# A change to a kernel

A Trainium2 kernel in raw Bass. Each change is traced through the code before it is run; then its result is given, and at the end why.

## The inputs

From the reference program:

~~~python
kernel_name = 'mk_gps_d2_gnn_r16_c5dbf4'
~~~

The reference program's inputs, by name, type and shape:

~~~text
x: float32 [625, 512]
src: int32 [20625]
dst: int32 [20625]
edge_attr_20: float32 [20625, 20]
edge_attr_4: float32 [20625, 4]
edge_weight: float32 [20625]
L0_gnn_W_l: float32 [512, 512]
L0_gnn_W_r: float32 [512, 512]
L0_gnn_b: float32 [512]
L0_mix_W_qkv: float32 [1536, 512]
L0_mix_W_proj: float32 [512, 512]
L0_mix_b_proj: float32 [512]
L0_ffn_r_w1: float32 [512, 128]
L0_ffn_r_b1: float32 [128]
L0_ffn_r_w2: float32 [128, 3]
L0_ffn_r_b2: float32 [3]
L0_ffn_wq0: float32 [512, 512]
L0_ffn_wk0: float32 [512, 512]
L0_ffn_wv0: float32 [512, 512]
L0_ffn_wo0: float32 [512, 512]
L0_ffn_wq1: float32 [512, 512]
L0_ffn_wk1: float32 [512, 256]
L0_ffn_wv1: float32 [512, 256]
L0_ffn_wo1: float32 [512, 512]
L0_ffn_wq2: float32 [512, 512]
L0_ffn_wk2: float32 [512, 64]
L0_ffn_wv2: float32 [512, 64]
L0_ffn_wo2: float32 [512, 512]
L1_gnn_w_in2f_s: float32 [128, 32]
L1_gnn_w_in2f_v: float32 [128, 32]
L1_gnn_W1: float32 [20, 32]
L1_gnn_b1: float32 [32]
L1_gnn_W2: float32 [32, 192]
L1_gnn_b2: float32 [192]
L1_gnn_w_f2o1_s: float32 [64, 128]
L1_gnn_w_f2o1_v: float32 [64, 128]
L1_gnn_w_f2o2_s: float32 [128, 128]
L1_gnn_w_f2o2_v: float32 [128, 128]
L1_mix_Wq: float32 [512, 512]
L1_mix_bq: float32 [512]
L1_mix_Wk: float32 [512, 512]
L1_mix_bk: float32 [512]
L1_mix_Wv: float32 [512, 512]
L1_mix_bv: float32 [512]
L1_mix_Wp: float32 [512, 512]
L1_mix_bp: float32 [512]
L1_ffn_positions: float32 [128, 512]
L1_ffn_scales: float32 [128]
L1_ffn_value_weight: float32 [128, 512, 512]
L1_ffn_out_W: float32 [512, 512]
L1_ffn_out_b: float32 [512]
~~~

## The kernel

This version passes the check below. Parts that the changes do not touch are left out, as marked.

~~~python
import concourse.bass as bass
import concourse.mybir as mybir
from contextlib import ExitStack
F32 = mybir.dt.float32
F32R = mybir.dt.float32r
BF16 = mybir.dt.bfloat16
F16 = mybir.dt.float16
I32 = mybir.dt.int32
ALU = mybir.AluOpType
ACT = mybir.ActivationFunctionType
AX = mybir.AxisListType
N = 625
D = 512
P = 125
T = N // P
K = D // 128
NT = 628
HN = NT // 2
E = 20625
ET = E // P
CH = 15
NCH = ET // CH
COUNT_CHUNKS = 2
COUNTS = -(-NCH // COUNT_CHUNKS)
COUNT_BANKS = 6
F_FIRST = 1
HALF = 313
FIELD = 4096.0
ROUND = 1.5 * 2.0 ** 35
CENTRE = FIELD / 2 - 1
GROUPS = 3
GT = 56
FT = 4
FSTEPS = GT // FT
FPAIRS = FSTEPS // 2
HALVES = 2 * FSTEPS
ROW_PARTS = (slice(0, 112), slice(112, P))
LANDED = 16 * len(ROW_PARTS)
F_CONSTS = 16 * 4 * GROUPS + 2 * LANDED
EDGE_STEPS = 7
HOT_S = 3
R = 20
F = 32
EB = 5
NB = CH // EB
HOT_V = EB - HOT_S
RING = 5
IS3 = 3.0 ** -0.5
ANCHORS = 128
DUOS = ANCHORS // 2
OPERANDS = 7
B11, T1, T2, B22, T3, B21, T4 = range(OPERANDS)
GROUPS_AFTER = (3, 6, 8, 11, 13, 16, 18)
DUO_GROUPS = 18
DUO_READS = 17
HEADS = 8
DH = D // HEADS
PAIRS = HEADS // 2
EPS = 1e-5
VW = 2 * DH + 2
TILES = [(0, 1), (2, 3), (4,)]
CONTEXT = [("num", 0)]
# ... lines 63 to 65 left out
CONTEXT_AND_ROWS = CONTEXT[:-1] + [("proj", 0)] + CONTEXT[-1:] + [("proj", 1), ("proj", 2)]
UNITS = [(s, i) for s, n in (
# ... lines 68 to 70 left out
LAG = 2
UNITS += [("mean", 0), ("hidden", 0), ("logits", 0)] + [(s, i) for s, n in (("xt1", T), ("q1", K), ("k1", K), ("v1", 3)) for i in range(n)]
ITEMS = HEADS * T
def attention_steps(i):
    done = i - LAG
    return (i if i < ITEMS else None, done // T - 1 if done > 0 and done % T == 0 else None,
            done if 0 <= done < ITEMS else None)
ATTENTION = []
# ... lines 79 to 89 left out
BY_SCALAR = {"score", "ov1"}
SPLIT = {"xt0", "xwl", "q0", "k0", "v0", "kv0", "ct0", "xt1", "q1", "k1", "v1", "probT", "attn",
         "xt2", "k2", "v2", "qT2", "kv2", "ct2", "xt3", "outT"}
WEIGHTS = [("L0_gnn_W_l", ("xwl", 2)), ("L0_q", ("q0", K - 1)), ("L0_gnn_W_r", ("xwr", 2)),
           ("L0_k", ("k0", 2)), ("L0_v", ("v0", 2)), ("L0_proj", ("proj0", 2)),
           ("F_q", ("q1", K - 1)), ("F_k", ("k1", K - 1)), ("F_v", ("v1", 2)), ("F_o", ("proj1", 2)),
           ("L1_q", ("q2", 2)), ("L1_k", ("k2", 2)), ("L1_v", ("v2", 2)), ("L1_p", ("proj2", 2)),
           ("out_W", ("final", 2))]
NUMBER = {u: n for n, u in enumerate(UNITS)}
WEIGHT = {n: i for i, (n, _) in enumerate(WEIGHTS)}
SIDE = (0, 0, 1, 0, 1, 0, 0, 1, 0, 1, 0, 1, 0, 1, 0)
LOADS = [SIDE[:w + 1].count(SIDE[w]) for w in range(len(WEIGHTS))]
SHARER = [max((e for e in range(w) if SIDE[e] == SIDE[w]), default=None) for w in range(len(WEIGHTS))]
BESIDE_FILTERS = [("xwl", t) for t in range(T)] + [("deg", t) for t in range(T)] + [("agg", t) for t in range(T)]
HALVES_AFTER = (2, 4, 6, 9, 11, 12, 13, 14, 15, 16, 19, 22, 25, 28, 28)
SLOT = {u: n % 4 for n, u in enumerate(UNITS)}
for n in range(NUMBER[("xwl", 0)], NUMBER[("agg", 2)] + 1):
    SLOT[UNITS[n]] = 3 - (n - NUMBER[("xwl", 0)]) % 2
SLOT_USER = {u: max((e for e in range(n) if SLOT[UNITS[e]] == SLOT[u]), default=None) for n, u in enumerate(UNITS)}
def unit_ending(stage, t):
    if stage == "deg":
        return ("deg", 0) if t == T - 1 else None
    for m, tiles in enumerate(TILES):
        if t == tiles[-1]:
            return stage, m
    return None
def halves_beside(n):
    return range(HALVES_AFTER[n - 1] if n else 0, HALVES_AFTER[n])
def steps_freed(n):
    return [h // 2 + 2 for h in halves_beside(n) if h % 2 and h // 2 + 2 < FSTEPS]
def drains(unit):
    mine = unit[0] in BY_SCALAR
    return sum((u[0] in BY_SCALAR) == mine for u in UNITS[:NUMBER[unit] + 1])
def splits(unit):
    return sum(u[0] in SPLIT for u in UNITS[:NUMBER[unit] + 1])
def count_end(m):
    return min(COUNT_CHUNKS * (m + 1), NCH) - 1
def count_bank(n):
    return n % COUNT_BANKS
def tile_columns(t):
    return slice(t * P, (t + 1) * P)
def halves(buf):
    return buf.rearrange("p (h n) -> p h n", h=2)
def build(nc, A, out):
    with ExitStack() as ctx:
        def sb(name, shape, dt, scope=ctx):
            return scope.enter_context(nc.sbuf_tensor(name, shape, dt))
        def sem(name):
            return ctx.enter_context(nc.semaphore(name))
        X = sb("X", [P, T, D], F32)
        with ExitStack() as s:
            keys_low_a = sb("keys_low_a", [128, HEADS // 2, NT], F32R, s)
        XN = sb("XN", [P, T, D], F32)
# ... lines 143 to 157 left out
            hTh = sb("hTh", [GROUPS * F + 1, 2, FT * P], F32R, s)
        with ExitStack() as s:
            RAW = sb("RAW", [128, 2, 2, K, D], F32, s)
            TS = sb("TS", [128, 4, 2, D], F32, s)
        with ExitStack() as s:
            sb("below_gat", [128, 3, K, D], F32, s)
            gatW = sb("gatW", [P, 3, CH, 128], F32, s)
        Wraw, Wh, Wl = ([None, None] for _ in range(3))
        for i in (1, 0):
            Wraw[i], Wh[i], Wl[i] = sb(f"Wraw{i}", [128, K, D], F32), sb(f"Wh{i}", [128, K, D], F32R), sb(f"Wl{i}", [128, K, D], F32R)
        rows = sb("rows", [P, 4, D], F32)
        ident = sb("ident", [128, 128], F32)
        ones = sb("ones", [128, 64], F32)
        onesr = sb("onesr", [128, 64], F32R)
        stats = sb("stats", [P, T, 6], F32)
        meanvar = sb("meanvar", [P, T, 2], F32)
        rstd = sb("rstd", [P, T], F32)
        rdeg = sb("rdeg", [P, T], F32)
        rden = sb("rden", [P, T, HEADS], F32)
# ... lines 177 to 195 left out
        srcF = sb("srcF", [P, ET], F32)
        dstI = sb("dstI", [P, ET], I32)
        iota16 = sb("iota16", [P, NT], F16)
        PS = ctx.enter_context(nc.psum_tensor("PS", [128, 8, 512], F32))
        with ExitStack() as area:
            with ExitStack() as s:
                hotS = sb("hotS", [P, 2, CH, N + 1], BF16, s)
                hotD = sb("hotD", [P, 2, CH, HALF + 1], BF16, s)
                dstMod = sb("dstMod", [P, ET], F32, s)
                dstWeight = sb("dstWeight", [P, ET], F32, s)
# ... lines 206 to 211 left out
                AT = sb("AT", [P, T, 2, HALF], F32, s)
# ... lines 213 to 224 left out
                XWl = sb("XWl", [P, T, D], F32R, s)
                sb("above_XW", [P, 2 * T * PAIRS * (VW - 2 * DH)], F32, s)
                QTh = sb("QTh", [128, K, NT], F32R, s)
                QTl = sb("QTl", [128, K, NT], F32R, s)
                sig = sb("sig", [P, T, D], F32, s)
                full = sb("full", [128, 3, 1024], F32, s)
                KVh = sb("KVh", [128, PAIRS, VW], F32R, s)
                KVl = sb("KVl", [128, PAIRS, VW], F32R, s)
        with ExitStack() as s:
            KEh = sb("KEh", [P, T, D], F32R, s)
            KEl = sb("KEl", [P, T, D], F32R, s)
        with ExitStack() as s:
            OTh = sb("OTh", [128, K, NT], F32R, s)
            OTl = sb("OTl", [128, K, NT], F32R, s)
        with ExitStack() as s:
            queries_both = sb("queries_both", [128, HEADS, NT], F32R, s)
            keys_high = sb("keys_high", [128, HEADS, NT], F32R, s)
            VFh = sb("VFh", [P, T, D], F32R, s)
            VFl = sb("VFl", [P, T, D], F32R, s)
# ... lines 244 to 247 left out
        with ExitStack() as s:
# ... lines 249 to 252 left out
            QS = sb("QS", [P, T, D], F32, s)
# ... lines 254 to 279 left out
        with ExitStack() as late:
# ... lines 281 to 288 left out
            XF = sb("XF", [128, K, 4 * P], F32, late)
            SF = sb("SF", [128, 4, 2, 2 * P], F32, late)
# ... lines 291 to 305 left out
        filters = nc.dram_tensor("filters", (P, GROUPS * GT, 128), F32, kind="Internal").ap()
        nodes = nc.dram_tensor("nodes", (N, 128), F32, kind="Internal").ap()
# ... lines 308 to 314 left out
        consts_ready = sem("consts_ready")
        vector_step = sem("vector_step")
        filled = sem("filled")
        drained_v = sem("drained_v")
        drained_s = sem("drained_s")
        value_ready = sem("value_ready")
        upper_ready = sem("upper_ready")
        var_ready = sem("var_ready")
        std_ready = sem("std_ready")
        xn_ready = sem("xn_ready")
        ids_ready = sem("ids_ready")
        hot_ready = sem("hot_ready")
        counted = sem("counted")
        copied = sem("copied")
        added = sem("added")
        at_upper = sem("at_upper")
        at_ready = sem("at_ready")
        at_final = sem("at_final")
        raised = sem("raised")
        lowered = sem("lowered")
        sig_ready = sem("sig_ready")
        x_bias = sem("x_bias")
# ... lines 337 to 410 left out
        def slot(unit):
            return PS[:, 2 * SLOT[unit]:2 * SLOT[unit] + 2, :]
        def score_row(unit):
            return slot(unit)[0:P].rearrange("p b n -> p (b n)")[:, 512 - HN:512 - HN + NT]
        def keys_low(head):
            return (keys_low_a if head < HEADS // 2 else keys_low_b)[:, head % (HEADS // 2)]
        def name_of(w):
            return WEIGHTS[w][0]
        def for_chunks(eng, body):
            body(0, 0, 0)
            with eng.Fori(0, (NCH - 3) // 2) as i:
                body(2 * i + 1, 1, i)
                body(2 * i + 2, 0, i + 1)
            body(NCH - 2, 1, NCH // 2 - 1)
            body(NCH - 1, 0, NCH // 2)
        def pair_behind(c):
            return c - F_FIRST if 0 <= c - F_FIRST < FPAIRS else None
        def for_duos(eng, body):
            body(0, 0, 0)
            body(1, 1, 0)
            with eng.Fori(0, DUOS // 2 - 2) as i:
                body(2 * i + 2, 0, i + 1)
                body(2 * i + 3, 1, i + 1)
            body(DUOS - 2, 0, DUOS // 2 - 1)
            body(DUOS - 1, 1, DUOS // 2 - 1)
        def last_duo(m):
            return isinstance(m, int) and m == DUOS - 1
        def operand_source(j, parity):
            raw = RAW[:, parity]
            if j in (B11, B21):
                return raw[:, 0, 0:2] if j == B11 else raw[:, 0, 2:4]
            if j == B22:
                return raw[:, 1, 2:4]
            return TS[:, (T1, T2, T3, T4).index(j)]
        def pair_blocks(bank_pair):
            return bank_pair[:, :, 0:PAIRS // 2 * VW].rearrange("p b (i n) -> p b i n", n=VW)
        def in_banks(blocks):
            return blocks.rearrange("p (b i) n -> p b i n", b=2)
        def by_pair(tile_rows):
            return tile_rows.rearrange("p t (r n) -> p t r n", r=PAIRS)
        def count_fields(m, s):
            if m == 0:
                return AT[:, s]
            return fields_a[:, s] if s < 2 else fields_b[:, s - 2]
        def before(n, limit):
            return isinstance(n, int) and n < limit
        def wait_drained(eng, unit):
            eng.wait_ge(drained_s if unit[0] in BY_SCALAR else drained_v, drains(unit))
        def move_rows(eng, dst, src, done):
            for r in ROW_PARTS:
                eng.dma_start(dst[r], src[r]).then_inc(done, 16)
        def radial_load(eng, c, i):
            eng.dma_start(radial[:, i], A["radial"][:, bass.ds(c, 1), :].rearrange("g a n -> g (a n)")).then_inc(radial_loaded[i], 16)
# ... lines 464 to 482 left out
            def load_weight(w):
                name = name_of(w)
                if name[:2] == "F_":
                    src = A["ffn"][bass.ds(option, 1), "qkvo".index(name[2])].rearrange("a (k p) n -> p (a k) n", p=128)
                else:
                    src = A[name].rearrange("(k p) n -> p k n", p=128)
                sp.dma_start(Wraw[SIDE[w]][:], src).then_inc(w_loaded[SIDE[w]], 16)
# ... lines 490 to 525 left out
            def fil_load(c, parity):
                move_rows(sp, fil[:, parity], filters[:, bass.ds(c * CH, CH), :], fil_loaded[parity])
            fil_load(0, 0)
            def v_load(m, parity):
                src = A["values"][bass.ds(2 * m, 2)].rearrange("a (p k) e -> p a k e", k=K)
                sp.dma_start(RAW[:, parity], src).then_inc(v_loaded[parity], 16)
# ... lines 532 to 544 left out
            def duo_loads(m, parity, _):
                if before(m, DUOS - 2) or not isinstance(m, int):
                    sp.wait_ge(op_lower, OPERANDS * (m + 1))
                    v_load(m + 2, parity)
# ... lines 549 to 557 left out
        def _(pool):
# ... lines 559 to 568 left out
            g.affine_select(out=ident[:], in_=ident[:], compare_op=ALU.not_equal, fill=1.0, base=0,
                            pattern=[[-1, 128]], channel_multiplier=1).then_inc(consts_ready, 1)
            g.tensor_copy(iota16[:], iotaI[:]).then_inc(consts_ready, 1)
            def split_weight(w):
                if w == WEIGHT["out_W"]:
                    pool.wait_ge(w_loaded[SIDE[w]], 16 * LOADS[w])
                    g.tensor_copy(Wh[SIDE[w]][:], Wraw[SIDE[w]][:]).then_inc(w_rounded, 1)
                pool.wait_ge(w_rounded, w + 1)
                g.tensor_tensor(Wl[SIDE[w]][:], Wraw[SIDE[w]][:], Wh[SIDE[w]][:].bitcast(F32), ALU.subtract).then_inc(w_split, 1)
            g.memset(W1d[:], 0.0).then_inc(f_zeroed, 1)
            g.memset(W2d[:], 0.0).then_inc(f_zeroed, 1)
# ... lines 580 to 586 left out
            g.tensor_tensor(W2l[:], W2d[:], W2h[:].bitcast(F32), ALU.subtract).then_inc(f_inputs, 1)
            pool.wait_ge(hot_ready, NCH)
            split_weight(0)
            pool.wait_ge(f_padded, 1)
# ... lines 591 to 599 left out
            for w in range(2, WEIGHT["F_v"] + 1):
                if w == 4:
                    pool.wait_ge(x_bias, 1)
                    for m, tiles in enumerate(TILES):
                        j = slice(tiles[0], tiles[-1] + 1)
                        pool.wait_ge(sig_ready, m + 1)
                        g.tensor_tensor(XN[:, j], XN[:, j], sig[:, j], ALU.mult).then_inc(silu_step, 1)
                        pool.wait_ge(silu_step, m + 1)
                        g.tensor_tensor(X[:, j], X[:, j], XN[:, j], ALU.add).then_inc(x_silu, 1)
                split_weight(w)
            split_weight(WEIGHT["F_o"])
# ... lines 611 to 620 left out
            def gather(t):
                c, u = t // CH, t % CH
                if u == 0 and c == 2:
                    pool.wait_ge(filled, NUMBER[("v2", 2)] + 1)
                if u % EB == 0 and c >= RING:
                    pool.wait_ge(edge_step, EDGE_STEPS * (NB * (c - RING) + u // EB + 1))
                g.indirect_dma_start(gats[c % RING][:, u, :], None, nodes,
                                     bass.IndirectOffsetOnAxis(ap=dstI[:, t:t + 1], axis=0)).then_inc(gathered[c % RING][u // EB], 16)
            pool.wait_ge(nodes_stored, LANDED)
            pool.wait_ge(edges_loaded, 2 * LANDED)
# ... lines 631 to 635 left out
            g.tensor_tensor(X[:], X[:], rows[:, 1:2, :].to_broadcast([P, T, D]), ALU.add).then_inc(x_bias2, 1)
            pool.wait_ge(edge_step, EDGE_STEPS * NB * (NCH - 1))
            pool.wait_ge(v_loaded[0], 16)
            raw = RAW[:, 0]
# ... lines 640 to 653 left out
            def operand_lowers(m, parity, _):
                for j in range(OPERANDS):
                    pool.wait_ge(op_upper, OPERANDS * m + j + 1)
                    g.tensor_tensor(OPl[:, j], operand_source(j, parity), OPh[:, j].bitcast(F32), ALU.subtract).then_inc(op_lower, 1)
                if before(m, 1):
                    pool.wait_ge(xn_ready, 4 * T)
                    pool.wait_ge(rows3_loaded, LANDED)
                    g.tensor_tensor(X[:], X[:], rows[:, 2:3, :].to_broadcast([P, T, D]), ALU.add).then_inc(x_bias3, 1)
# ... lines 662 to 664 left out
        def _(act):
            a = nc.scalar
            def layer_std(n):
                act.wait_ge(var_ready, n + 1)
                a.activation(rstd[:], meanvar[:, :, 1], ACT.Sqrt, bias=epsc[:, 0:1]).then_inc(std_ready, 1)
            def upper(unit, dst, src, scale=1.0):
                a.activation(dst, src, ACT.Copy, scale=scale).then_inc(upper_ready, 1)
            def wait_filled(unit):
                act.wait_ge(filled, NUMBER[unit] + 1)
            def weight_upper(w):
                act.wait_ge(w_loaded[SIDE[w]], 16 * LOADS[w])
                if SHARER[w] is not None:
                    wait_filled(WEIGHTS[SHARER[w]][1])
                a.activation(Wh[SIDE[w]][:], Wraw[SIDE[w]][:], ACT.Copy).then_inc(w_rounded, 1)
            def transposed_upper(stage):
                for j in range(T):
                    u = (stage, j)
                    wait_filled(u)
                    upper(u, XTh[:, :, tile_columns(j)], slot(u)[:, 0, 0:K * P].rearrange("p (k n) -> p k n", k=K))
            act.wait_ge(consts_ready, 2)
            layer_std(0)
            transposed_upper("xt0")
            def softplus(j):
                for i in range(2):
                    n = 2 * j + i
                    act.wait_ge(f_first, n + 1)
                    if n == 0:
                        act.wait_ge(f_consts, F_CONSTS)
                    if j > 0:
                        act.wait_ge(f_hidden, n - 1)
                    z = PS[0:GROUPS * F, 6 + i, 0:FT * P]
                    a.activation(soft[:, i], z, ACT.Abs, bias=b1c[:, 0:1]).then_inc(f_abs, 1)
                    a.activation(hidden_h[:, n], z, ACT.Relu, bias=b1c[:, 0:1]).then_inc(f_relu, 1)
                    if j < FPAIRS - 1:
                        radial_load(act, n + 2, i)
                for i in range(2):
                    act.wait_ge(f_abs, 2 * j + i + 1)
                    a.activation(soft[:, i], soft[:, i], ACT.Exp, scale=-1.0).then_inc(f_exp, 1)
                for i in range(2):
                    act.wait_ge(f_exp, 2 * j + i + 1)
                    act.wait_ge(f_relu, 2 * j + i + 1)
                    a.activation(soft[:, i], soft[:, i], ACT.Ln, scale=0.5, bias=halfc[0:GROUPS * F, 0:1]).then_inc(f_ln, 1)
            for c in range(NCH):
                m = c // COUNT_CHUNKS
                if c == count_end(m):
                    for s in range(T):
                        n = T * m + s
                        act.wait_ge(counted, T * c + s + 1)
                        if m >= 2:
                            act.wait_ge(added, n - T + 1)
                        f = count_fields(m, s)
                        a.activation(f[:, 0, :], PS[0:P, count_bank(n), 0:HALF], ACT.Identity, bias=roundc[:, 1:2]).then_inc(copied, 1)
                        act.wait_ge(copied, n + 1)
                        a.activation(f[:, 1, :], f[:, 0, :], ACT.Identity, bias=roundc[:, 0:1]).then_inc(raised, 1)
                if c == NCH - 2:
                    weight_upper(0)
# ... lines 721 to 723 left out
            def hidden_upper(n):
                act.wait_ge(f_hidden, n + 1)
                if n >= 2:
                    act.wait_ge(f_second, 2 * n - 2)
                a.activation(hTh[0:GROUPS * F, n % 2], hidden_h[:, n], ACT.Copy).then_inc(f_upper, 1)
            hidden_upper(0)
            hidden_upper(1)
            for n, (stage, t) in enumerate(BESIDE_FILTERS):
# ... lines 732 to 738 left out
                if n == 1:
                    act.wait_ge(at_final, 1)
                    a.activation(ATh[:, :, 0:2 * HALF], AT[:].rearrange("p t h n -> p t (h n)"), ACT.Copy).then_inc(at_upper, 1)
                if (stage, t) == ("deg", 0):
                    weight_upper(1)
            n_full = [0]
            def upper_of_full(unit, dst, view, buf=full):
                src = view(buf[:, n_full[0] % 3])
                n_full[0] += 1
                act.wait_ge(value_ready, n_full[0])
                upper(unit, dst, src)
            def blocks_upper(stage, kvh, zeroed):
                u = ("kv" + stage, 0)
                wait_filled(u)
                act.wait_ge(zeroed, 2)
                for h, o in enumerate((0, DH)):
                    parts = pair_blocks(slot(u)[o:o + DH])
                    a.activation(in_banks(kvh[o:o + DH, :, o:o + DH]), parts[:, :, :, o:o + DH], ACT.Copy)
                    last = a.activation(in_banks(kvh[o:o + DH, :, 2 * DH + h:2 * DH + h + 1]), parts[:, :, :, 2 * DH:2 * DH + 1], ACT.Copy)
                last.then_inc(upper_ready, 1)
            def context_upper(stage, dst):
                for j in range(T):
                    u = ("ct" + stage, j)
                    wait_filled(u)
                    upper(u, dst[:, :, tile_columns(j)], slot(u)[:, 0, 0:K * P].rearrange("p (k n) -> p k n", k=K))
# ... lines 764 to 771 left out
            for m, tiles in enumerate(TILES):
                j = slice(tiles[0], tiles[-1] + 1)
                wait_drained(act, ("xwr", m))
                a.activation(sig[:, j], XN[:, j], ACT.Sigmoid).then_inc(sig_ready, 1)
            weight_upper(4)
            for m, tiles in enumerate(TILES):
# ... lines 778 to 834 left out
            def exponentials(stage, m, n, tiles):
                act.wait_ge(z_ready, n + 1)
                b = full2[0:P, n % 3, 0:len(tiles) * D]
                a.activation(b, b, ACT.Exp).then_inc(e_ready, 1)
# ... lines 839 to 866 left out
            def rounds(c, parity, _):
                for b in range(NB):
# ... lines 869 to 875 left out
                    for i in range(HOT_S):
                        a.activation(distance[:, i], iota16[:], ACT.Abs,
                                     bias=negsrc[:, bass.ds(c * CH + b * EB + HOT_V + i, 1)]).then_inc(distance_ready, 1)
                    for i in range(HOT_S):
                        act.wait_ge(distance_ready, HOT_S * n + i + 1)
                        a.activation(hotE[:, q, HOT_V + i, :], distance[:, i], ACT.Relu, bias=ones[0:P, 0:1], scale=-1.0).then_inc(hot_s, 1)
            for_chunks(act, rounds)
            u = ("os1", 0)
            wait_filled(u)
            a.activation(halves(absT[:]), slot(u)[:, :, 0:HN], ACT.Abs, scale=0.125).then_inc(s_abs, 1)
            act.wait_ge(s_abs, 1)
            a.activation(absT[:], absT[:], ACT.Exp, scale=-1.0).then_inc(s_exp, 1)
            act.wait_ge(s_exp, 1)
            a.activation(absT[:], absT[:], ACT.Ln, scale=0.5, bias=halfc[:, 0:1]).then_inc(s_ln, 1)
            for c in range(3):
                u = ("ov1", c)
                wait_filled(u)
                a.activation(halves(ov1T[:, c]), slot(u)[:, :, 0:HN], ACT.Copy, scale=0.125).then_inc(drained_s, 1)
            def operand_uppers(m, parity, half):
                for j in range(OPERANDS):
                    if j == B11:
                        act.wait_ge(v_loaded[parity], 16 * (half + 1))
                    if j in (T1, T2, T3, T4):
                        act.wait_ge(t_summed, 4 * m + (T1, T2, T3, T4).index(j) + 1)
                    if not before(m, 1):
                        act.wait_ge(v_product, DUO_GROUPS * m - DUO_GROUPS + GROUPS_AFTER[j])
                    a.activation(OPh[:, j], operand_source(j, parity), ACT.Copy).then_inc(op_upper, 1)
            act.wait_ge(scattered, NB * NCH)
            operand_uppers(0, 0, 0)
            layer_std(3)
            act.wait_ge(anchors_step, 3)
            for j in range(T):
                act.wait_ge(xn_ready, 3 * T + j + 1)
                if j:
                    act.wait_ge(norms_ready, j)
                a.activation(square[:], XN[:, j], ACT.Square, accum_out=normsq[:, j:j + 1]).then_inc(norms_ready, 1)
            transposed_upper("xt3")
            for n, j in enumerate((0, 1, 3, 2)):
# ... lines 914 to 919 left out
            def later_uppers(m, parity, half):
                if not before(m, 1):
                    operand_uppers(m, parity, half)
# ... lines 923 to 925 left out
        def _(dve):
            v = nc.vector
            step = [0]
            def link(ins):
                step[0] += 1
                ins.then_inc(vector_step, 1)
                dve.wait_ge(vector_step, step[0])
            def statistics(unit, tiles):
                if unit:
                    wait_drained(dve, unit)
                for j in tiles:
                    ins = v.bn_stats(stats[:, j], X[:, j])
                return ins
            def layer_norm(n, last):
                link(last)
                for j in range(T):
                    ins = v.bn_aggr(meanvar[:, j], stats[:, j])
                ins.then_inc(var_ready, 1)
                dve.wait_ge(std_ready, n + 1)
                link(v.reciprocal(rstd[:], rstd[:]))
                for j in range(T):
                    v.tensor_scalar(XN[:, j], X[:, j], meanvar[:, j, 0:1], rstd[:, j:j + 1],
                                    ALU.subtract, ALU.mult).then_inc(xn_ready, 1)
            def wait_filled(unit):
                dve.wait_ge(filled, NUMBER[unit] + 1)
            def rest(unit, dst, value, upper_part, units=1):
                dve.wait_ge(upper_ready, splits(unit))
                v.tensor_tensor(dst, value, upper_part.bitcast(F32), ALU.subtract).then_inc(drained_v, units)
            def transposed_rest(stage):
                for j in range(T):
                    u = (stage, j)
                    c = slice(j * P, (j + 1) * P)
                    ins = slot(u)[:, 0, 0:K * P].rearrange("p (k n) -> p k n", k=K)
                    if j == T - 1:
                        dve.wait_ge(upper_ready, splits(u))
                        link(v.tensor_tensor(XTl[:, :, c], ins, XTh[:, :, c].bitcast(F32), ALU.subtract))
                        v.tensor_copy(XTh[:, :, N:NT], XTh[:, :, N - 1:N].bitcast(F32).to_broadcast([128, K, NT - N]))
                        v.tensor_copy(XTl[:, :, N:NT], XTl[:, :, N - 1:N].bitcast(F32).to_broadcast([128, K, NT - N])).then_inc(drained_v, 1)
                    else:
                        rest(u, XTl[:, :, c], ins, XTh[:, :, c])
            dve.wait_ge(edges_loaded, 2 * LANDED)
            v.tensor_copy(srcF[:], srcI[:])
            link(v.tensor_copy(dstF[:], dstI[:]))
            link(v.tensor_scalar(dstHigh[:], dstF[:], float(HALF), None, ALU.is_ge))
            v.scalar_tensor_tensor(out=dstMod[:], in0=dstHigh[:], scalar=-float(HALF), in1=dstF[:], op0=ALU.mult, op1=ALU.add)
            link(v.tensor_scalar(dstWeight[:], dstHigh[:], FIELD - 1.0, 1.0, ALU.mult, ALU.add))
            dve.wait_ge(consts_ready, 2)
            def one_hot(c, parity, u):
                t = c * CH + u
                v.tensor_scalar(hotS[:, parity, u, :], iota16[:, 0:N + 1], srcF[:, bass.ds(t, 1)], None, ALU.is_equal)
                return v.tensor_scalar(hotD[:, parity, u, :], iota16[:, 0:HALF + 1], dstMod[:, bass.ds(t, 1)],
                                       dstWeight[:, bass.ds(t, 1)], ALU.is_equal, ALU.mult)
            for u in range(CH):
                ins = one_hot(0, 0, u)
            ins.then_inc(hot_ready, 1)
            dve.wait_ge(x_loaded, LANDED)
            layer_norm(0, statistics(None, range(T)))
            transposed_rest("xt0")
            for c in range(NCH):
                m = c // COUNT_CHUNKS
                if c < NCH - 1:
                    if c > 0:
                        dve.wait_ge(counted, T * c)
                    for u in range(CH):
                        ins = one_hot(c + 1, (c + 1) % 2, u)
                    ins.then_inc(hot_ready, 1)
                if c == count_end(m):
                    for s in range(T):
                        n = T * m + s
                        f = count_fields(m, s)
                        dve.wait_ge(raised, n + 1)
                        if m == 0:
                            v.tensor_scalar(f[:, 1, :], f[:, 1, :], ROUND, None, ALU.subtract).then_inc(lowered, 1)
                            dve.wait_ge(lowered, n + 1)
                            v.tensor_tensor(f[:, 0, :], f[:, 0, :], f[:, 1, :], ALU.subtract).then_inc(added, 1)
# ... lines 1001 to 1009 left out
                if j is not None:
                    for i in range(2):
                        n = 2 * j + i
                        dve.wait_ge(f_ln, n + 1)
                        v.tensor_tensor(hidden_h[:, n], hidden_h[:, n], soft[:, i], ALU.add).then_inc(f_hidden, 1)
            dve.wait_ge(counted, T * NCH)
            v.memset(hTh[GROUPS * F:GROUPS * F + 1].bitcast(F32), 1.0)
            v.memset(hTl[GROUPS * F:GROUPS * F + 1].bitcast(F32), 0.0).then_inc(f_padded, 1)
            dve.wait_ge(f_inputs, 3)
            def scale_half(q):
                n, h = q // 2, q % 2
                if n >= 2 and h == 0:
                    dve.wait_ge(f_stored[n % 2], LANDED * (n // 2))
                dve.wait_ge(f_second, q + 1)
                r = factor[:, q * 2 * GROUPS:(q + 1) * 2 * GROUPS, :].rearrange("p (s g) k -> p s (g k)", s=2)
                v.tensor_tensor(filt[:, n % 2, 2 * h:2 * h + 2].rearrange("p s (m f) -> p s m f", f=F),
                                PS[0:P, 2 * h:2 * h + 2, 0:GROUPS * 128].rearrange("p s (m f) -> p s m f", f=F),
                                r.unsqueeze(3).to_broadcast([P, 2, 4 * GROUPS, F]), ALU.mult).then_inc(f_scaled, 1)
            for n, (stage, t) in enumerate(BESIDE_FILTERS):
# ... lines 1029 to 1054 left out
                if n == 2:
                    dve.wait_ge(at_upper, 1)
                    v.tensor_tensor(ATl[:, :, 0:2 * HALF], AT[:].rearrange("p t h n -> p t (h n)"),
                                    ATh[:, :, 0:2 * HALF].bitcast(F32), ALU.subtract).then_inc(at_ready, 1)
            for i in range(2):
                dve.wait_ge(f_stored[i], LANDED * FPAIRS)
            pend = []
            valued = []
            def buffer_for(unit):
                if len(valued) >= 3:
                    wait_drained(dve, valued[-3])
                valued.append(unit)
                return full[:, (len(valued) - 1) % 3]
            def value(unit, write, finish):
                buf = buffer_for(unit)
                wait_filled(unit)
                write(buf)
                pend.append(lambda: finish(buf))
                if len(pend) > 1:
                    pend.pop(0)()
            def flush():
                while pend:
                    pend.pop(0)()
            def relu(unit, dst, up, rows_, cols, width):
                def view(buf):
                    return buf[0:rows_, 0:cols * width].rearrange("p (c n) -> p c n", c=cols)
                value(unit, lambda buf: v.tensor_scalar(view(buf), slot(unit)[0:rows_, 0:cols, 0:width], 0.0, DH ** -0.5,
                                                        ALU.max, ALU.add).then_inc(value_ready, 1),
                      lambda buf: rest(unit, dst, view(buf), up))
# ... lines 1084 to 1086 left out
            for m, tiles in enumerate(TILES):
                u, j = ("xwr", m), slice(tiles[0], tiles[-1] + 1)
                wait_filled(u)
                wait_drained(dve, ("agg", m))
                v.tensor_tensor(XN[:, j], slot(u)[0:P, 0:len(tiles), :], XN[:, j], ALU.add).then_inc(drained_v, 1)
            for m, tiles in enumerate(TILES):
                j = slice(tiles[0], tiles[-1] + 1)
# ... lines 1094 to 1141 left out
            def add_rows(u, m):
                tiles = TILES[m]
                j = slice(tiles[0], tiles[-1] + 1)
                wait_filled(u)
                dve.wait_ge(x_silu, m + 1)
                v.tensor_tensor(X[:, j], slot(u)[0:P, 0:len(tiles), :], X[:, j], ALU.add).then_inc(drained_v, 1)
                return statistics(u, tiles)
            def rows_of(tile_row):
                return tile_row.rearrange("p (i h e) -> p i h e", i=2, e=DH)
# ... lines 1151 to 1224 left out
            def by_head(buf, nt):
                return buf.rearrange("p (h e) -> p h e", e=DH)[:, 0:nt * HEADS, :]
            def shifted(stage, n, m, tiles, bias):
                u, nt = (stage, m), len(tiles)
                z = full2[0:P, n % 3]
                if n >= 3:
                    wait_drained(dve, ("q2", n - 3))
                wait_filled(u)
                link(v.tensor_tensor(z[:, 0:nt * D].rearrange("p (t d) -> p t d", d=D), slot(u)[0:P, 0:nt, :],
                                     rows[:, bias:bias + 1, :].to_broadcast([P, nt, D]), ALU.add))
                link(v.tensor_reduce(headmax[:, n % 3, 0:nt * HEADS], by_head(z, nt), AX.X, ALU.max))
                v.tensor_tensor(by_head(z, nt), by_head(z, nt), headmax[:, n % 3, 0:nt * HEADS].unsqueeze(2).to_broadcast([P, nt * HEADS, DH]),
                                ALU.subtract).then_inc(z_ready, 1)
            def normalised(n, tiles, dst, done):
                nt = len(tiles)
                dve.wait_ge(e_ready, n + 1)
                z = full2[0:P, n % 3]
                link(v.tensor_reduce(headsum[:, n % 3, 0:nt * HEADS], by_head(z, nt), AX.X, ALU.add))
                link(v.reciprocal(headsum[:, n % 3, 0:nt * HEADS], headsum[:, n % 3, 0:nt * HEADS]))
                v.tensor_tensor(dst(z), by_head(z, nt), headsum[:, n % 3, 0:nt * HEADS].unsqueeze(2).to_broadcast([P, nt * HEADS, DH]),
                                ALU.mult).then_inc(done, 1)
            def split_weight(w):
                dve.wait_ge(w_rounded, w + 1)
                v.tensor_tensor(Wl[SIDE[w]][:], Wraw[SIDE[w]][:], Wh[SIDE[w]][:].bitcast(F32), ALU.subtract).then_inc(w_split, 1)
# ... lines 1249 to 1266 left out
            def buffer2_for(unit):
                wait_drained(dve, valued[-3])
                valued.append(unit)
                full2_used[0] += 1
                return full2[:, (full2_used[0] - 1) % 3]
# ... lines 1272 to 1292 left out
            def add_projection():
                for m, tiles in enumerate(TILES):
                    u, j = ("proj2", m), slice(tiles[0], tiles[-1] + 1)
                    wait_filled(u)
                    v.tensor_tensor(X[:, j], slot(u)[0:P, 0:len(tiles), :], X[:, j], ALU.add).then_inc(drained_v, 1)
            def lower(n, q):
                dve.wait_ge(msg_upper, n + 1)
                v.tensor_tensor(msgl[:, q].rearrange("p t (k f) -> p t k f", f=F), msg[:, q, :, 0:8, :],
                                msgh[:, q].rearrange("p t (k f) -> p t k f", f=F).bitcast(F32), ALU.subtract).then_inc(msg_lower, 1)
# ... lines 1302 to 1315 left out
                    def after(k):
                        dve.wait_ge(edge_step, EDGE_STEPS * n + k)
# ... lines 1318 to 1416 left out
            def weigh(m, parity, half):
                follow = 1 - parity, half + parity
                def read(n, group, bank, t, which, previous):
                    dve.wait_ge(v_product, DUO_GROUPS * m + group)
                    w = attn[:, t, bass.ds(2 * m + which, 1)]
                    if before(m, 1) and previous <= 0:
                        v.tensor_scalar(XN[:, t], PS[0:P, bank, :], w, None, ALU.mult).then_inc(v_added, 1)
                    else:
                        dve.wait_ge(v_added, DUO_READS * m + previous)
                        v.scalar_tensor_tensor(out=XN[:, t], in0=PS[0:P, bank, :], scalar=w, in1=XN[:, t],
                                               op0=ALU.mult, op1=ALU.add).then_inc(v_added, 1)
# ... lines 1428 to 1461 left out
        def _(pe):
            mm = nc.tensor.matmul
            def begin(unit):
                if SLOT_USER[unit] is not None:
                    wait_drained(pe, UNITS[SLOT_USER[unit]])
            def product(dst, left, right, start, stop, resumed=False):
                (lh, ll), (rh, rl) = left, right
                mm(dst, lh, rh, start=start, stop=False, skip_group_check=resumed)
                mm(dst, lh, rl, start=False, stop=False, skip_group_check=resumed)
                return mm(dst, ll, rh, start=False, stop=stop, skip_group_check=resumed)
            def finish(ins):
                ins.then_inc(filled, 1)
            def transposes(stage, xn_count, src=XN, interleaved=False):
                for j in range(T):
                    u = (stage, j)
                    begin(u)
                    if xn_count is not None:
                        pe.wait_ge(xn_ready, xn_count + j + 1)
                    for k in range(K):
                        c = slice(k, D, K) if interleaved else slice(k * 128, (k + 1) * 128)
                        ins = nc.tensor.transpose(slot(u)[:, 0, k * P:(k + 1) * P], src[:, j, c], ident[0:P, 0:P])
                    finish(ins)
            def row_unit(stage, w, m, left, turned, beside):
# ... lines 1485 to 1499 left out
            def node_rows(stage, w, left=(XTh, XTl), turned=None, beside=None):
                for m in range(len(TILES)):
                    row_unit(stage, w, m, left, turned, beside)
# ... lines 1503 to 1507 left out
                        pe.wait_ge(w_split, w + 1)
                    c = slice(f * 128, (f + 1) * 128)
                    for h in range(2):
                        n = slice(h * HN, (h + 1) * HN)
                        for k in range(K):
                            ins = product(slot(u)[:, h, 0:HN], (Wh[SIDE[w]][:, k, c], Wl[SIDE[w]][:, k, c]),
                                          (XTh[:, k, n], XTl[:, k, n]), k == 0, k == K - 1)
                    finish(ins)
            pe.wait_ge(consts_ready, 2)
            transposes("xt0", 0)
            wait_drained(pe, ("xt0", T - 1))
            def first_layer(j):
                for i in range(2):
                    n = 2 * j + i
                    pe.wait_ge(radial_loaded[i], 16 * (j + 1))
                    if j > 0:
                        pe.wait_ge(f_abs, n - 1)
                        pe.wait_ge(f_relu, n - 1)
                    mm(PS[0:GROUPS * F, 6 + i, 0:FT * P], W1d[:], radial[:, i], start=True, stop=True).then_inc(f_first, 1)
            for c in range(NCH):
                m, parity = c // COUNT_CHUNKS, c % 2
                pe.wait_ge(hot_ready, c + 1)
                for s in range(T):
                    n = T * m + s
                    if c == m * COUNT_CHUNKS and n >= COUNT_BANKS:
                        pe.wait_ge(copied, n - COUNT_BANKS + 1)
                    for u in range(CH):
                        ins = mm(PS[0:P, count_bank(n), 0:HALF], hotS[:, parity, u, s * P:(s + 1) * P], hotD[:, parity, u, 0:HALF],
                                 start=(c == m * COUNT_CHUNKS and u == 0), stop=(c == count_end(m) and u == CH - 1))
                    ins.then_inc(counted, 1)
                if c == F_FIRST:
                    pe.wait_ge(f_consts, F_CONSTS)
                if pair_behind(c) is not None:
                    first_layer(pair_behind(c))
            def second_layer(stage, t):
                for q in halves_beside(BESIDE_FILTERS.index((stage, t))):
                    n, h = q // 2, q % 2
                    if q == 0:
                        pe.wait_ge(copied, T * COUNTS)
                        pe.wait_ge(f_inputs, 3)
                    if h == 0:
# ... lines 1549 to 1585 left out
            def linear_attention(n, kh, kl, vh, vl, qh, ql, kv, ctx):
# ... lines 1587 to 1589 left out
                wait_drained(pe, ("v" + n, 2))
                pe.wait_ge(v_padded, 1 if n == "0" else 2)
                for r in range(PAIRS):
                    c, i = slice(r * 128, (r + 1) * 128), r % 2 * VW
# ... lines 1594 to 1749 left out
                def plain(t, k):
                    c = tile_columns(t)
                    return XTh[:, k, c], XTl[:, k, c]
                def summed(j, i, k):
                    c = tile_columns(i)
                    return Sh[:, j, k, c], Sl[:, j, k, c]
                def added(n):
                    pe.wait_ge(v_added, DUO_READS * m + n)
                def group(bank, j, left, start, stop):
                    for k in range(2):
                        ins = product(PS[0:P, bank, :], left(k), (OPh[:, j, k], OPl[:, j, k]), start and k == 0, stop and k == 1, resumed=True)
                    ins.then_inc(v_product, 1)
                def operand(j):
                    pe.wait_ge(op_lower, OPERANDS * m + j + 1)
# ... lines 1764 to 1808 left out
def kernel(**inputs):
# ... lines 1810 to 1856 left out
    A = {n: nc.dram_tensor("in_" + n, x.shape, mb.dt.from_np(x.dtype), kind="ExternalInput").ap() for n, x in arrays.items()}
    out = nc.dram_tensor("out", (N, D), mb.dt.float32, kind="ExternalOutput").ap()
# ... lines 1859 to 1862 left out
~~~

## The check

Each version is built for the chip and then run in the instruction-level simulator with its race detector on. The run must end, and the outputs must be finite and agree with the reference within bounds. A version can fail by a data race, a semaphore race, a deadlock, NaN or inf, wrong values, a read of memory that it has not written, or a refusal by the build. The simulator fills memory that was never written with NaN and refuses most reads of bytes that still belong to an earlier tile.

## Change 1, to the kernel above

~~~diff
--- before.py
+++ after.py
@@ -23,6 +23,7 @@
 COUNT_CHUNKS = 2
 COUNTS = -(-NCH // COUNT_CHUNKS)
 COUNT_BANKS = 6
+HOT_A = 4
 F_FIRST = 1
 HALF = 313
 FIELD = 4096.0
@@ -102,7 +103,7 @@
 SHARER = [max((e for e in range(w) if SIDE[e] == SIDE[w]), default=None) for w in range(len(WEIGHTS))]
 BESIDE_FILTERS = [("xwl", t) for t in range(T)] + [("deg", t) for t in range(T)] + [("agg", t) for t in range(T)]
 HALVES_AFTER = (2, 4, 6, 9, 11, 12, 13, 14, 15, 16, 19, 22, 25, 28, 28)
-SLOT = {u: n % 4 for n, u in enumerate(UNITS)}
+SLOT = {u: 3 if u[0] == "xt0" else n % 4 for n, u in enumerate(UNITS)}
 for n in range(NUMBER[("xwl", 0)], NUMBER[("agg", 2)] + 1):
     SLOT[UNITS[n]] = 3 - (n - NUMBER[("xwl", 0)]) % 2
 SLOT_USER = {u: max((e for e in range(n) if SLOT[UNITS[e]] == SLOT[u]), default=None) for n, u in enumerate(UNITS)}
@@ -164,7 +165,13 @@
             gatW = sb("gatW", [P, 3, CH, 128], F32, s)
         Wraw, Wh, Wl = ([None, None] for _ in range(3))
         for i in (1, 0):
-            Wraw[i], Wh[i], Wl[i] = sb(f"Wraw{i}", [128, K, D], F32), sb(f"Wh{i}", [128, K, D], F32R), sb(f"Wl{i}", [128, K, D], F32R)
+            Wraw[i], Wh[i] = sb(f"Wraw{i}", [128, K, D], F32), sb(f"Wh{i}", [128, K, D], F32R)
+            if i == 0:
+                with ExitStack() as s:
+                    away = sb("away", [P, HOT_A, HALF + 1], F32, s)
+                    minusMod = sb("minusMod", [P, ET], F32, s)
+                    minusWeight = sb("minusWeight", [P, ET], F32, s)
+            Wl[i] = sb(f"Wl{i}", [128, K, D], F32R)
         rows = sb("rows", [P, 4, D], F32)
         ident = sb("ident", [128, 128], F32)
         ones = sb("ones", [128, 64], F32)
@@ -324,6 +331,9 @@
         xn_ready = sem("xn_ready")
         ids_ready = sem("ids_ready")
         hot_ready = sem("hot_ready")
+        signs_ready = sem("signs_ready")
+        away_ready = sem("away_ready")
+        hot_a = sem("hot_a")
         counted = sem("counted")
         copied = sem("copied")
         added = sem("added")
@@ -681,9 +691,24 @@
                     u = (stage, j)
                     wait_filled(u)
                     upper(u, XTh[:, :, tile_columns(j)], slot(u)[:, 0, 0:K * P].rearrange("p (k n) -> p k n", k=K))
+            def act_one_hots(c):
+                if c >= 2:
+                    act.wait_ge(counted, T * (c - 1))
+                if c >= 1:
+                    act.wait_ge(hot_a, HOT_A * c)
+                for i in range(HOT_A):
+                    t = c * CH + CH - HOT_A + i
+                    a.activation(away[:, i], iota16[:, 0:HALF + 1], ACT.Abs, bias=minusMod[:, t:t + 1]).then_inc(away_ready, 1)
+                for i in range(HOT_A):
+                    t = c * CH + CH - HOT_A + i
+                    act.wait_ge(away_ready, HOT_A * c + i + 1)
+                    a.activation(hotD[:, c % 2, CH - HOT_A + i, :], away[:, i], ACT.Relu, bias=dstWeight[:, t:t + 1],
+                                 scale=minusWeight[:, t:t + 1]).then_inc(hot_a, 1)
             act.wait_ge(consts_ready, 2)
+            act.wait_ge(signs_ready, 1)
+            act_one_hots(0)
+            act_one_hots(1)
             layer_std(0)
-            transposed_upper("xt0")
             def softplus(j):
                 for i in range(2):
                     n = 2 * j + i
@@ -706,6 +731,10 @@
                     a.activation(soft[:, i], soft[:, i], ACT.Ln, scale=0.5, bias=halfc[0:GROUPS * F, 0:1]).then_inc(f_ln, 1)
             for c in range(NCH):
                 m = c // COUNT_CHUNKS
+                if 1 <= c < NCH - 1:
+                    act_one_hots(c + 1)
+                if c == 1:
+                    transposed_upper("xt0")
                 if c == count_end(m):
                     for s in range(T):
                         n = T * m + s
@@ -936,11 +965,14 @@
                 for j in tiles:
                     ins = v.bn_stats(stats[:, j], X[:, j])
                 return ins
-            def layer_norm(n, last):
+            def variances(last):
                 link(last)
                 for j in range(T):
                     ins = v.bn_aggr(meanvar[:, j], stats[:, j])
                 ins.then_inc(var_ready, 1)
+            def layer_norm(n, last=None):
+                if last is not None:
+                    variances(last)
                 dve.wait_ge(std_ready, n + 1)
                 link(v.reciprocal(rstd[:], rstd[:]))
                 for j in range(T):
@@ -951,8 +983,8 @@
             def rest(unit, dst, value, upper_part, units=1):
                 dve.wait_ge(upper_ready, splits(unit))
                 v.tensor_tensor(dst, value, upper_part.bitcast(F32), ALU.subtract).then_inc(drained_v, units)
-            def transposed_rest(stage):
-                for j in range(T):
+            def transposed_rest(stage, tiles=range(T)):
+                for j in tiles:
                     u = (stage, j)
                     c = slice(j * P, (j + 1) * P)
                     ins = slot(u)[:, 0, 0:K * P].rearrange("p (k n) -> p k n", k=K)
@@ -969,25 +1001,33 @@
             link(v.tensor_scalar(dstHigh[:], dstF[:], float(HALF), None, ALU.is_ge))
             v.scalar_tensor_tensor(out=dstMod[:], in0=dstHigh[:], scalar=-float(HALF), in1=dstF[:], op0=ALU.mult, op1=ALU.add)
             link(v.tensor_scalar(dstWeight[:], dstHigh[:], FIELD - 1.0, 1.0, ALU.mult, ALU.add))
+            v.tensor_scalar(minusMod[:], dstMod[:], -1.0, None, ALU.mult)
+            v.tensor_scalar(minusWeight[:], dstWeight[:], -1.0, None, ALU.mult).then_inc(signs_ready, 1)
             dve.wait_ge(consts_ready, 2)
             def one_hot(c, parity, u):
                 t = c * CH + u
-                v.tensor_scalar(hotS[:, parity, u, :], iota16[:, 0:N + 1], srcF[:, bass.ds(t, 1)], None, ALU.is_equal)
+                ins = v.tensor_scalar(hotS[:, parity, u, :], iota16[:, 0:N + 1], srcF[:, bass.ds(t, 1)], None, ALU.is_equal)
+                if u >= CH - HOT_A:
+                    return ins
                 return v.tensor_scalar(hotD[:, parity, u, :], iota16[:, 0:HALF + 1], dstMod[:, bass.ds(t, 1)],
                                        dstWeight[:, bass.ds(t, 1)], ALU.is_equal, ALU.mult)
             for u in range(CH):
                 ins = one_hot(0, 0, u)
             ins.then_inc(hot_ready, 1)
             dve.wait_ge(x_loaded, LANDED)
-            layer_norm(0, statistics(None, range(T)))
-            transposed_rest("xt0")
+            variances(statistics(None, range(T)))
+            for u in range(CH):
+                ins = one_hot(1, 1, u)
+            ins.then_inc(hot_ready, 1)
+            layer_norm(0)
             for c in range(NCH):
                 m = c // COUNT_CHUNKS
-                if c < NCH - 1:
-                    if c > 0:
-                        dve.wait_ge(counted, T * c)
+                if 1 <= c < NCH - 1:
+                    dve.wait_ge(counted, T * c)
                     for u in range(CH):
                         ins = one_hot(c + 1, (c + 1) % 2, u)
+                        if c == 1 and u % 3 == 1:
+                            transposed_rest("xt0", (u // 3,))
                     ins.then_inc(hot_ready, 1)
                 if c == count_end(m):
                     for s in range(T):
@@ -1471,8 +1511,8 @@
                 return mm(dst, ll, rh, start=False, stop=stop, skip_group_check=resumed)
             def finish(ins):
                 ins.then_inc(filled, 1)
-            def transposes(stage, xn_count, src=XN, interleaved=False):
-                for j in range(T):
+            def transposes(stage, xn_count, src=XN, interleaved=False, tiles=range(T)):
+                for j in tiles:
                     u = (stage, j)
                     begin(u)
                     if xn_count is not None:
@@ -1514,8 +1554,6 @@
                                           (XTh[:, k, n], XTl[:, k, n]), k == 0, k == K - 1)
                     finish(ins)
             pe.wait_ge(consts_ready, 2)
-            transposes("xt0", 0)
-            wait_drained(pe, ("xt0", T - 1))
             def first_layer(j):
                 for i in range(2):
                     n = 2 * j + i
@@ -1527,6 +1565,7 @@
             for c in range(NCH):
                 m, parity = c // COUNT_CHUNKS, c % 2
                 pe.wait_ge(hot_ready, c + 1)
+                pe.wait_ge(hot_a, HOT_A * (c + 1))
                 for s in range(T):
                     n = T * m + s
                     if c == m * COUNT_CHUNKS and n >= COUNT_BANKS:
@@ -1535,7 +1574,10 @@
                         ins = mm(PS[0:P, count_bank(n), 0:HALF], hotS[:, parity, u, s * P:(s + 1) * P], hotD[:, parity, u, 0:HALF],
                                  start=(c == m * COUNT_CHUNKS and u == 0), stop=(c == count_end(m) and u == CH - 1))
                     ins.then_inc(counted, 1)
+                    if c == 1:
+                        transposes("xt0", 0, tiles=(s,))
                 if c == F_FIRST:
+                    wait_drained(pe, ("xt0", T - 1))
                     pe.wait_ge(f_consts, F_CONSTS)
                 if pair_behind(c) is not None:
                     first_layer(pair_behind(c))
~~~

### Trace

1. Hunks in order.
   - `HOT_A = 4` is added.
   - `SLOT` sends all five "xt0" units to slot 3, which is PSUM banks 6 and 7.
   - `away`, `minusMod` and `minusWeight` are allocated in a closed scope where `Wl[0]` then goes.
   - Semaphores `signs_ready`, `away_ready` and `hot_a` are added.
   - ScalarE gets `act_one_hots(c)` for the last four `hotD` slices of a chunk. Its `transposed_upper("xt0")` moves to c == 1.
   - VectorE: `layer_norm` is divided into `variances` and the rest, the two sign tensors are written, `one_hot` skips `hotD` for u >= 11, chunk 1 is made early, and `transposed_rest` runs per tile inside c == 1.
   - TensorE: the xt0 transposes go between the counting groups of c == 1, `hot_a` is waited for, and `wait_drained` moves to `F_FIRST`.

2. Sizes. T = 5, ET = 165, CH = 15, NCH = 11. Per partition `away` takes 4*314*4 = 5024 B and each sign tensor 165*4 = 660 B, in all 6344 B. `Wl0` takes 4*512*4 = 8192 B, so the three lie wholly inside it and the layout does not grow.

3. Is `Wl[0]` written while ScalarE still reads those bytes? Its first visible writer is Pool's `split_weight(0)`, which waits `w_rounded` >= 1. That increment is in `weight_upper(0)`, issued by ScalarE at `c == NCH - 2`, i.e. 9. At c = 9, `act_one_hots(10)`, the last call, stands earlier in the same iteration. The Trainium skill's PSUM page calls ScalarE's queue strict FIFO, so the rounding completes after those reads. `hot_ready` alone would not have covered this; `w_rounded` does. Lines 143 to 157 hold other overlaid scopes whose contents are left out. `hTh`, in one of them, is used while xwl needs `Wl[0]`, so `hTh` itself cannot lie on these bytes, and that scope likely does not reach them.

4. Who writes the new operands first? `minusMod` reads `dstMod`, written before the instruction that `link(... dstWeight ...)` waits for. `minusWeight` reads `dstWeight`, which is that linked instruction. `signs_ready` is on the later of the two, and ScalarE runs `act.wait_ge(signs_ready, 1)` before its first one-hot. `iota16` carries the second `consts_ready` increment, and ScalarE waits for 2. All are written before being read.

5. Are the values equal? away = |iota - dstMod|, then Relu(w - w*away). At distance 0 the result is w, either 1 or 4096. At distance d >= 1 it is w(1 - d) <= 0, hence 0. Integers up to 313 are exact in fp16, and 1 and 4096 are exact in bf16. The ScalarE page allows scale and bias as [P,1] pointer operands and applies one fused multiply-add. The results match `is_equal` times weight.

6. `away` reuse. For c = 0 the four Abs results make `away_ready` 1..4, and Relu i waits `HOT_A * c + i + 1`. For c = 1, `act.wait_ge(hot_a, 4)` has all four Relus finished before `away` is overwritten. For c = 10 the wait is 40. Each buffer is read after its own increment and rewritten after its reader's.

7. `hotD` reuse. ScalarE writes slices 11..14 of parity c % 2, VectorE slices 0..10, so they are disjoint. For c = 2 ScalarE waits `counted` >= 5 (chunk 0 done); for c = 10, >= 45 (chunk 8 done). TensorE waits `hot_ready` >= c+1 and `hot_a` >= 4(c+1): 4 for chunk 0, 44 for chunk 10. That closes both the write and the read side.

8. `hot_ready` total: one for chunk 0, one for the early chunk 1, nine from c = 1..9, so 11 = NCH. Pool's `wait_ge(hot_ready, NCH)` is still met. `one_hot` returns the `hotS` instruction at u = 14, and it comes last in VectorE's FIFO. In c == 1 `transposed_rest` does not assign the outer `ins`.

9. Does the early chunk 1 block the start? VectorE increments `var_ready`, makes chunk 1, then waits `std_ready`. ScalarE runs one-hots 0 and 1, which wait only for `signs_ready`, `consts_ready` and their own semaphores, then `layer_std(0)`. No cycle arises. Later callers pass `last`, so `layer_norm(n, last)` acts as before.

10. PSUM for the transposes. At c = 1, m = 0 and n = 0..4 use banks 0..4, whose groups stay open from chunk 0. The transposes write `slot(u)[:, 0]`, bank 6. By the PSUM page a clear covers only the output's own bank, so the open sums survive. `first_layer(0)` writes banks 6 and 7 at the end of c = 1, behind `wait_drained(pe, ("xt0", T - 1))`.

11. Handshake at c = 1, tile 0: TensorE `begin` finds no earlier user and waits `xn_ready` >= 1. ScalarE, after `act_one_hots(2)` (needs `counted` 5, given by chunk 0), waits `filled` and writes `XTh`. VectorE, past `counted` >= 5, reaches u = 1 and runs tile 0's rest. Tile 1's `begin` then waits on tile 0's drain. The rests fall at u = 1, 4, 7, 10, 13 for tiles 0..4, all five and in order. The chain is TensorE, ScalarE, VectorE, TensorE, with no backward wait. Each reader of bank 6 waits for the one before it, so no collision on that bank appears.

12. Can ScalarE's counting copies block this? `count_end(0)` = 1, and those copies follow `transposed_upper`, while VectorE's `raised` waits follow all its rests. TensorE's chunk 1 needs no `copied`. Chunk 2 needs `hot_a` 12, from `act_one_hots(2)`, before the transposes on ScalarE. The cycle is avoided.

13. A middle trip, c = 5. ScalarE waits `counted` >= 25 (chunk 4 done) before making chunk 6. TensorE's chunk 5 needs `hot_a` 24, made at ScalarE's c = 4. TensorE's `first_layer` after chunk 4 is pair 3 and needs `f_abs` of pair 2. The softplus placement, lines 721 to 723, is left out. One-hots come first in each ScalarE iteration, so TensorE has a full chunk of lead: a softplus at c waiting for that iteration's `f_first` is served. The last trip, c = 9, makes chunk 10 after `counted` 45; c = 10 makes none.

14. Slot change downstream. The first xwl unit in slot 3 now waits on ("xt0", 4), already drained. The first in slot 2 has no earlier user, but the old user there was an xt0 unit drained long before, so nothing effective is lost. Bank 4 and 5 safety after counting comes from `copied` in `second_layer`, partly left out and unchanged. `NUMBER`, `splits` and `drains` do not depend on `SLOT`.

15. Buffers overlaid on the hot area: VectorE waits `counted` >= 55 before its later writes. TensorE's chunk 10 waited `hot_a` 44, so ScalarE's reads of `dstWeight` are finished by then. Pool passes `w_rounded` first, which also follows them.

16. Weighing. No fault was found on the printed lines. The riskiest new access is the scratch inside `Wl[0]`, closed by `pool.wait_ge(w_rounded, w + 1)` behind `weight_upper(0)` at c = 9. What remains is the unseen placement of softplus and of the overlaid scopes. The forecast is a pass.

Verdict before the run: it passes the check (chance of passing: 87 in 100).

### Result

The version passed the check.

## Why change 1 passed

A near version failed with a data race:

~~~text
RaceCondition: Single-core race (core 0)
WRITE(away) without proper synchronization with prior op WRITE(hotS) which is DVE instruction #8, but this WRITE is only synchronized with DVE instructions through #7.
Prior Instruction I-2746 : DVE TensorScalarPtr wait:S[consts_ready]>=2 out=[dt.bfloat16@hotS_set:[[18780, 125], [1, 626]]] in=[dt.float16@iota16_set:[[628, 125], [1, 626]], dt.float32@srcF_set:[[165, 125], [1, 1]]] op0=AluOpType.is_equal reverse0=False op1=AluOpType.bypass reverse1=False apply_transpose=False is_tensor_scalar_addr=False is_scalar_tensor_tensor=False is_tensor_tensor_scan=False negate_second_output=False 
[cut]
~~~

From that version to this one:

~~~diff
--- before.py
+++ after.py
@@ -166,5 +166,11 @@
         Wraw, Wh, Wl = ([None, None] for _ in range(3))
         for i in (1, 0):
-            Wraw[i], Wh[i], Wl[i] = sb(f"Wraw{i}", [128, K, D], F32), sb(f"Wh{i}", [128, K, D], F32R), sb(f"Wl{i}", [128, K, D], F32R)
+            Wraw[i], Wh[i] = sb(f"Wraw{i}", [128, K, D], F32), sb(f"Wh{i}", [128, K, D], F32R)
+            if i == 0:
+                with ExitStack() as s:
+                    away = sb("away", [P, HOT_A, HALF + 1], F32, s)
+                    minusMod = sb("minusMod", [P, ET], F32, s)
+                    minusWeight = sb("minusWeight", [P, ET], F32, s)
+            Wl[i] = sb(f"Wl{i}", [128, K, D], F32R)
         rows = sb("rows", [P, 4, D], F32)
         ident = sb("ident", [128, 128], F32)
@@ -232,8 +238,4 @@
                 KVh = sb("KVh", [128, PAIRS, VW], F32R, s)
                 KVl = sb("KVl", [128, PAIRS, VW], F32R, s)
-        with ExitStack() as s:
-            away = sb("away", [P, HOT_A, HALF + 1], F32, s)
-            minusMod = sb("minusMod", [P, ET], F32, s)
-            minusWeight = sb("minusWeight", [P, ET], F32, s)
         with ExitStack() as s:
             KEh = sb("KEh", [P, T, D], F32R, s)
~~~

The easiest thing to break was the placement of the three ScalarE scratch tensors. ScalarE starts `act_one_hots(0)` after only `consts_ready` >= 2 and `signs_ready` >= 1, so `away` must lie on bytes that nobody else uses early.

In the near version `away`, `minusMod` and `minusWeight` stood in a scope opened where the scopes of the hot area had just been closed. The message reports WRITE(away) against a prior WRITE(hotS), a DVE `is_equal` into `hotS`, with `away` ordered only through DVE instruction #7. That fits `signs_ready`, which is incremented before the first `one_hot`. So `away` shared bytes with live `hotS`, and no wait separated the two writers.

The passing version allocates the three between `Wh[0]` and `Wl[0]`, so `Wl[0]` goes over them instead. They take 6344 of its 8192 bytes. The first printed writer of `Wl[0]` is Pool's `split_weight(0)`, behind `pool.wait_ge(w_rounded, w + 1)`. That increment comes from `weight_upper(0)`, which ScalarE issues at c = 9 after `act_one_hots(10)`, its last use of the scratch. `pool.wait_ge(hot_ready, NCH)` also puts Pool after VectorE's sign writes. The rule deciding the near failure is the message's: overlapping bytes need a synchronised order.

On a chip. No chip run of this version is shown, and a pass in the simulator leaves that open.

The trace in hindsight. The forecast was right. Step 3 decided it: it traced the scratch inside `Wl[0]` to `w_rounded`, and step 16 named that as the riskiest access.

In step 14, "the old user there" is the xt0 unit that `n % 4` put in slot 2 before the change. `begin` for the first xwl in slot 2 waits on nothing now, because under the new `SLOT` no xt0 unit uses banks 4 and 5; their earlier use is counting, with `COUNT_BANKS = 6`. The step's next sentence, on `copied`, gives the guard that matters.

Steps 13 and 14 lean on left-out lines, the softplus placement and `second_layer`; step 3 guesses at lines 143 to 157. The pass settles these for the simulator only.

To carry over. When scratch tensors are laid over an existing buffer, check that the buffer's other user is not live at the same time, and that its first write is ordered after the last scratch access, for example by a wait for an increment on that access, or on a later compute instruction or drain, of that engine.
